# A change to a kernel

A Trainium2 kernel in Tile for eight cores. Each change is traced through the code before it is run; then its result is given, and at the end why.

## The inputs

From the reference program:

~~~python
kernel_name = 'mk_macaron_d1_jaxref_r4_6d1dfb'
~~~

The reference program's inputs, by name, type and shape, before any split over the cores:

~~~text
L0_attn_x: bfloat16 [4, 1024, 256]
L0_attn_proj_w: bfloat16 [2, 256, 1024]
L0_attn_proj_b: bfloat16 [2, 1024]
L0_attn_reto_w: bfloat16 [2, 256, 256]
L0_attn_reto_b: bfloat16 [2, 256]
L0_attn_ln1_g: bfloat16 [2, 256]
L0_attn_ln1_b: bfloat16 [2, 256]
L0_attn_ln2_g: bfloat16 [2, 256]
L0_attn_ln2_b: bfloat16 [2, 256]
L0_attn_ffn1_w: bfloat16 [2, 256, 1024]
L0_attn_ffn1_b: bfloat16 [2, 1024]
L0_attn_ffn2_w: bfloat16 [2, 1024, 256]
L0_attn_ffn2_b: bfloat16 [2, 256]
L0_attn_lnf_g: bfloat16 [256]
L0_attn_lnf_b: bfloat16 [256]
L0_ffn_router_w: bfloat16 [256, 16]
L0_ffn_router_bias: bfloat16 [16]
L0_ffn_expert_gate_w: bfloat16 [15, 256, 128]
L0_ffn_expert_up_w: bfloat16 [15, 256, 128]
L0_ffn_expert_down_w: bfloat16 [15, 128, 256]
L0_ffn_conv_w: bfloat16 [128, 256, 3]
L0_ffn_shared_up_w: bfloat16 [256, 128]
L0_ffn_shared_down_w: bfloat16 [128, 256]
~~~

## The kernel

This version passes the check below.

~~~python
import numpy as np
import concourse.bass as bass
import concourse.tile as tile
from concourse import mybir
from concourse.libnrt import PhysicalAddress, get_dma_mask_from_physical, logical_to_physical_core_id
F32 = mybir.dt.float32
BF = mybir.dt.bfloat16
F16 = mybir.dt.float16
ACT = mybir.ActivationFunctionType
ALU = mybir.AluOpType
AX = mybir.AxisListType
EPS = 1e-5
NE = 15
T = 256
NB = 3
DVE_EVERY = 2
AHEAD = 200
GROUP = [list(range(8))]
def input_shard_spec():
    return {"L0_attn_x": (("core_a", "core_b"), None, None)}
def _consts():
    head = np.arange(256) // 16
    gam = 1.0 - 2.0 ** (-5.0 - head.astype(np.float64))
    n = np.arange(T)
    def chan(a):
        return a.reshape(2, 128, -1).transpose(1, 0, 2).reshape(128, -1)
    gq = chan(gam[:, None] ** (n[None, :] - 128.0))
    gk = chan(gam[:, None] ** (128.0 - n[None, :]))
    g = np.concatenate([gq, gk], 1).astype(np.float32)
    p = np.arange(128)
    blk = (p[:, None] // 16 == p[None, :] // 16).astype(np.float64)
    pm = ((p[:, None] % 32) // 16 == (np.arange(32)[None, :] // 16)).astype(np.float64)
    ev = ((p // 16) % 2 == 0).astype(np.float64)[:, None]
    f = np.concatenate([ev, 1 - ev, pm, blk], 1).astype(np.float32)
    sel = np.zeros((16, NE, 128))
    for e in range(NE):
        sel[e, e, :] = 1.0
    sel = sel.reshape(16, NE * 128).astype(np.float16)
    r = np.zeros((2, 128, 12), np.float32)
    g256 = chan((gam ** 256)[:, None])
    for par in range(2):
        r[par, :, 0:2] = g256 if par else 0.0
        r[par, :, 2:4] = g256 ** 3 if par else g256
        r[par, :, 4:6] = g256 ** 2
        r[par, :, 6:8] = g256 if par else 0.0
        r[par, :, 8] = par
        r[par, :, 9] = 1 - par
        r[par, :, 10] = par
        r[par, :, 11] = 1.0
        r[par, 0:2, 11] = par
    return g, f, sel, r.reshape(2 * 128, 12)
def kernel(tc, ins, outs):
    nc = tc.nc
    g_np, f_np, s_np, r_np = _consts()
    g_d = nc.inline_tensor(g_np, name="c_g")
    f_d = nc.inline_tensor(f_np, name="c_f")
    s_d = nc.inline_tensor(s_np, name="c_s")
    r_d = nc.inline_tensor(r_np, name="c_r")
    x_d = ins["L0_attn_x"][0]
    out = outs[0]
    with (
        tc.sbuf_pool(name="const", bufs=1) as cp,
        tc.sbuf_pool(name="wts", bufs=1) as wp,
        tc.sbuf_pool(name="act", bufs=1) as ap,
        tc.sbuf_pool(name="work", bufs=3) as wk,
        tc.sbuf_pool(name="small", bufs=3) as sm,
        tc.psum_pool(name="ps", bufs=4) as ps,
    ):
        body = tc.block(name="body", schedule_with_timeline_sim=True)
        body.__enter__()
        vpid = nc.vector.partition_id()
        partner = (vpid // 2) * 2 + (1 - vpid % 2)
        dum = cp.tile([1, 2], F32, name="dum")
        nc.vector.memset(dum[:], 0.0)
        nc.scalar.activation(dum[:], dum[:], ACT.Silu)
        xb = [ap.tile([128, 2, 256], BF, name=f"xb{s}") for s in range(2)]
        xq = ap.tile([128, 2, 2, 256], BF, name="xq", tag="gathered1_B")
        nc.sync.dma_start(xq[:], x_d[0:2 * T, :].rearrange("(q t p) d -> p q t d", p=128, t=2))
        cf = cp.tile([128, f_np.shape[1]], F32, name="cf")
        nhalf = cp.tile([128, 4], F32, name="nhalf")[:]
        nc.gpsimd.memset(nhalf, -0.5)
        def on_diagonal(dt, name, op=ALU.is_equal):
            t = cp.tile([128, 128], dt, name=name)
            nc.gpsimd.memset(t[:], 1.0)
            nc.gpsimd.affine_select(t[:], t[:], pattern=[[1, 128]], compare_op=op, fill=0.0, base=0, channel_multiplier=-1)
            return t[:]
        ident32 = on_diagonal(F32, "ident32")
        ident = on_diagonal(F16, "ident")
        par = nc.sync.partition_id() % 2
        rw = wp.tile([128, 2, 16], BF, name="rw")
        nc.scalar.dma_start(rw[:], ins["L0_ffn_router_w"][:, :].rearrange("(p j) e -> p j e", j=2))
        xh = ap.tile([4, 256], BF, name="xh")
        nc.vector.tensor_copy(xb[0][:], xq[:, bass.ds(vpid % 2, 1), :, :].rearrange("p q t d -> p (q t) d"))
        nc.scalar.dma_start(xh[0:2, :], x_d[T - 2:T, :])
        gw = wp.tile([128, NE, 2, 128], BF, name="gw")
        uw = wp.tile([128, NE, 2, 128], BF, name="uw")
        dw = wp.tile([128, NE, 256], BF, name="dw")
        def load_experts(e0, e1):
            es = slice(e0, e1)
            nc.sync.dma_start(gw[:, es], ins["L0_ffn_expert_gate_w"][es].rearrange("e (p j) i -> p e j i", j=2))
            nc.sync.dma_start(uw[:, es], ins["L0_ffn_expert_up_w"][es].rearrange("e (p j) i -> p e j i", j=2))
            nc.sync.dma_start(dw[:, es], ins["L0_ffn_expert_down_w"][es].rearrange("e i h -> i e h"))
        load_experts(0, 2)
        rb = wp.tile([128, 16], BF, name="rb")
        nc.scalar.dma_start(rb[:], ins["L0_ffn_router_bias"][:].partition_broadcast(128))
        sel = cp.tile([16, NE, 128], F16, name="sel")
        nc.scalar.dma_start(sel[:], s_d[:, :].rearrange("p (e m) -> p e m", m=128))
        load_experts(2, 4)
        nc.sync.dma_start(xb[1][:], x_d[bass.ds(par * T + 2 * T, T), :].rearrange("(t p) d -> p t d", p=128))
        nc.sync.dma_start(xh[2:4, :], x_d[bass.ds(par * T + 2 * T - 2, 2), :])
        load_experts(4, 7)
        load_experts(7, 11)
        load_experts(11, 15)
        fac = cp.tile([128, 12], F32, name="fac")
        nc.sync.dma_start(fac[:], r_d[bass.ds(par * 128, 128), :])
        cw = ap.tile([128, 768], BF, name="cw", tag="gathered0_B")
        nc.sync.dma_start(cw[:], ins["L0_ffn_conv_w"][:, :, :].rearrange("i h k -> i (h k)"))
        suw = wp.tile([128, 2, 128], BF, name="suw")
        nc.sync.dma_start(suw[:], ins["L0_ffn_shared_up_w"][:, :].rearrange("(p j) i -> p j i", j=2))
        sdw = wp.tile([128, 256], BF, name="sdw")
        nc.sync.dma_start(sdw[:], ins["L0_ffn_shared_down_w"][:, :])
        ev = cf[:, 0:1]
        od = cf[:, 1:2]
        pmask = cf[:, 2:34]
        blk = cf[:, 34:162]
        vec = cp.tile([52, 128], BF, name="vec")
        row = 0
        vrow = {}
        for nm in ("ln1_g", "ln1_b", "ln2_g", "ln2_b"):
            nc.sync.dma_start(vec[row:row + 4, :], ins["L0_attn_" + nm][:, :].rearrange("l (j p) -> (l j) p", p=128))
            vrow[nm] = row
            row += 4
        for nm in ("proj_b", "ffn1_b"):
            nc.sync.dma_start(vec[row:row + 16, :], ins["L0_attn_" + nm][:, :].rearrange("l (j p) -> (l j) p", p=128))
            vrow[nm] = row
            row += 16
        nvec = row
        gg = cp.tile([128, 2, 2, T], F32, name="gg")
        nc.sync.dma_start(gg[:], g_d[:, :].rearrange("p (a j n) -> p a j n", a=2, j=2))
        nc.sync.dma_start(cf[:], f_d[:, :])
        pw, ow, f1w, f2w = [], [], [], []
        frow = cp.tile([128, 2 * 256], BF, name="frow")
        nc.vector.memset(frow[:], 0.0)
        for l in range(2):
            t = wp.tile([128, 2, 1024], BF, name=f"pw{l}")
            nc.sync.dma_start(t[:], ins["L0_attn_proj_w"][l].rearrange("(j p) n -> p j n", p=128))
            pw.append(t)
            nc.sync.dma_start(frow[0:1, l * 256:l * 256 + 256], ins["L0_attn_proj_b"][l:l + 1, 512:768])
            t = wp.tile([128, 2, 256], BF, name=f"ow{l}")
            nc.sync.dma_start(t[:], ins["L0_attn_reto_w"][l].rearrange("(j p) n -> p j n", p=128))
            ow.append(t)
            t = wp.tile([128, 2, 1024], BF, name=f"f1w{l}")
            nc.sync.dma_start(t[:], ins["L0_attn_ffn1_w"][l].rearrange("(j p) n -> p j n", p=128))
            f1w.append(t)
            t = wp.tile([128, 8, 256], BF, name=f"f2w{l}")
            nc.sync.dma_start(t[:], ins["L0_attn_ffn2_w"][l].rearrange("(j p) n -> p j n", p=128))
            f2w.append(t)
        obias = cp.tile([128, 4, 256], BF, name="obias")
        for l in range(2):
            nc.sync.dma_start(obias[:, 2 * l], ins["L0_attn_reto_b"][l:l + 1, :].rearrange("o d -> (o d)").partition_broadcast(128))
            nc.sync.dma_start(obias[:, 2 * l + 1], ins["L0_attn_ffn2_b"][l:l + 1, :].rearrange("o d -> (o d)").partition_broadcast(128))
        lnf = cp.tile([128, 2, 256], BF, name="lnf")
        nc.sync.dma_start(lnf[:, 0], ins["L0_attn_lnf_g"][:].partition_broadcast(128))
        nc.sync.dma_start(lnf[:, 1], ins["L0_attn_lnf_b"][:].partition_broadcast(128))
        identb = on_diagonal(BF, "identb")
        caus = on_diagonal(F16, "caus", ALU.is_ge)
        ones = cp.tile([128, 128], BF, name="ones")
        nc.vector.memset(ones[:], 0.0)
        nc.vector.memset(ones[0:1, :], 1.0)
        vpads = []
        for s in range(2):
            v = ap.tile([128, 2, 8, 64], F16, name=f"vpad{s}")
            nc.vector.memset(v[:], 0.0)
            vpads.append(v)
        cwT = wp.tile([128, 3, 2, 128], BF, name="cwT")
        vecT = cp.tile([128, nvec], F32, name="vecT")
        hbx = cp.tile([128, 16], F32, name="hbx")
        def prep_conv():
            for k in range(3):
                for j in range(2):
                    pt = ps.tile([128, 8, 128], BF, name="ptc", tag="accB", bufs=1)[:, 0]
                    nc.tensor.transpose(pt, cw[:].rearrange("p (h s) -> p h s", s=6)[:, :, j * 3 + k], identb)
                    nc.scalar.copy(cwT[:, k, j], pt)
        def prep_vec():
            pv0 = ps.tile([128, 1024], BF, name="pv0", tag="accB", bufs=1)[:, 0:nvec]
            nc.tensor.transpose(pv0, vec[:nvec, :], identb[0:nvec, 0:nvec])
            nc.vector.tensor_copy(vecT[:], pv0)
            nc.vector.tensor_scalar(hbx[:], vecT[:, vrow["proj_b"]:vrow["proj_b"] + 16], 0.5, None, op0=ALU.mult)
        def behind(inst, lead):
            tc.add_manual_dep(inst.ins, lead.ins.name, mybir.DependencyInfo(mybir.DependencyClass.NoSync, mybir.DependencyReason.DATA), reason="issue order")
        table = {"now": "silu", "silu": [], "gelu": []}
        def in_turn(kind, inst):
            if kind != table["now"]:
                table["now"] = kind
                table[kind] = []
            other = table["gelu" if kind == "silu" else "silu"]
            for o in other:
                behind(inst, o)
            table[kind].append(inst)
        def col(nm, i):
            return vecT[:, vrow[nm] + i:vrow[nm] + i + 1]
        hb = {}
        tal = {}
        own = {}
        def ahead(f):
            def g(*a, **k):
                with tc.high_priority(offset=AHEAD):
                    return f(*a, **k)
            return g
        class Stream:
            def __init__(self, s):
                self.s = s
                self.n = "AB"[s]
                self.x1 = self.at([128, 2, 256], F32, "x1")
                self.y = self.at([128, 2, 256], F32, "y")
            def at(self, shape, dt, name):
                return ap.tile(shape, dt, name=f"{name}_{self.n}", tag=f"{name}_{self.n}")
            def st(self, shape, dt, name, bufs=2):
                return sm.tile(shape, dt, name=f"{name}_{self.n}", tag=f"{name}_{self.n}", bufs=bufs)
            @ahead
            def stats(self, src, twice=False):
                mv = self.st([128, 2, 2], F32, "mv")
                n = 4 if twice else 2
                rs = self.st([128, 4], F32, "rs")[:, 0:n]
                ve = self.st([128, 4], F32, "ve")[:, 0:n]
                for t in range(2):
                    st = self.st([128, 6], F32, "bst", 4)
                    nc.vector.bn_stats(st[:], src[:, t])
                    nc.vector.bn_aggr(mv[:, t], st[:])
                nc.vector.tensor_scalar(ve[:, 0:2], mv[:, :, 1], EPS, None, op0=ALU.add)
                if twice:
                    nc.vector.tensor_scalar(ve[:, 2:4], mv[:, :, 1], 1.0 + EPS, EPS * EPS, op0=ALU.mult, op1=ALU.add)
                self.last_pow = nc.gpsimd.tensor_tensor(rs, ve, nhalf[:, 0:n], op=ALU.pow)
                return mv, rs
            @ahead
            def normalise(self, dst, src, mv, rs):
                nm = self.st([128, 2], F32, "nm")
                nc.vector.scalar_tensor_tensor(nm[:], mv[:, :, 0], -1.0, rs, op0=ALU.mult, op1=ALU.mult)
                nc.vector.tensor_scalar(dst[:, 0], src[:, 0], mv[:, 0, 0:1], rs[:, 0:1], op0=ALU.subtract, op1=ALU.mult)
                nc.scalar.activation(dst[:, 1], src[:, 1], ACT.Identity, bias=nm[:, 1:2], scale=rs[:, 1:2])
            @ahead
            def to_channels(self, xn, dst, g, b):
                pt = ps.tile([128, 2, 2, T], F16, name="pt", tag="acc" + self.n, bufs=1)
                for t in range(2):
                    for j in range(2):
                        nc.tensor.transpose(pt[:, 0, j, t * 128:(t + 1) * 128], xn[:, t, j * 128:(j + 1) * 128], ident)
                nc.scalar.activation(dst[:, 0], pt[:, 0, 0], ACT.Identity, bias=b(0), scale=g(0))
                nc.vector.tensor_scalar(dst[:, 1], pt[:, 0, 1], g(1), b(1), op0=ALU.mult, op1=ALU.add)
            @ahead
            def moe_in(self, xsrc, first):
                mv, rs = self.stats(xsrc)
                self.xn = xn = self.at([128, 2, 256], F32, "xn")
                if first and self.s == 0:
                    for t in range(2):
                        nc.vector.tensor_scalar(xn[:, t], xsrc[:, t], mv[:, t, 0:1], rs[:, t:t + 1], op0=ALU.subtract, op1=ALU.mult)
                else:
                    self.normalise(xn, xsrc, mv, rs)
                self.xnT = xnT = self.at([128, 2, 2 + T], F16, "xnT")
                self.xnL = xnL = self.at([128, 2, T], BF, "xnL")
                pt = ps.tile([128, 2, T], F32, name="ptf", tag="acc" + self.n, bufs=1)
                for t in range(2):
                    for j in range(2):
                        nc.tensor.transpose(pt[:, j, t * 128:(t + 1) * 128], xn[:, t].rearrange("p (c j) -> p c j", j=2)[:, :, j], ident32)
                nc.scalar.copy(xnT[:, :, 2:2 + T], pt[:])
                nc.vector.tensor_tensor(xnL[:], pt[:], xnT[:, :, 2:2 + T], op=ALU.subtract)
            def halo_send(self):
                hin = self.st([128, 4], F16, "hin", 1)
                nc.gpsimd.tensor_copy(hin[:].rearrange("p (j k) -> p j k", j=2), self.xnT[:, :, T:T + 2])
                hall = self.at([128, 8, 4], F16, "hall")
                with tc.collective(replica_groups=GROUP, shared_outs=[hall[:]], sems=1, stream=self.n) as cc:
                    (rv,) = cc.sems
                    inc = cc.remote_dma_broadcast_einops(hall[:], hin[:], remote_sem=rv, repeat="R p f -> S p R f")
                    cc.wait_inc(rv, inc, acquire=[hall[:]])
                hb[self.s] = hall
            def halo_recv(self):
                dst = self.xnT[:, :, 0:2]
                def slot(k):
                    return hb[k][:, bass.ds(partner, 1), :].rearrange("p r (j k) -> p (r j) k", j=2)
                if self.s == 0:
                    nc.vector.tensor_scalar(dst, slot(0), fac[:, 8:9], None, op0=ALU.mult)
                else:
                    ht = self.st([128, 2, 2], F32, "ht", 1)
                    nc.vector.tensor_scalar(ht[:], slot(0), fac[:, 9:10], None, op0=ALU.mult)
                    nc.vector.scalar_tensor_tensor(dst, slot(1), fac[:, 10:11], ht[:], op0=ALU.mult, op1=ALU.add)
            @ahead
            def router(self):
                lg_ps = ps.tile([128, 16, 2, 16], F32, name="lg_ps", tag="acc" + self.n, bufs=1)[:, 0]
                for t in range(2):
                    for j in range(2):
                        ts = slice(t * 128, (t + 1) * 128)
                        for k, xs in enumerate((self.xnT[:, j, 2 + t * 128:2 + (t + 1) * 128], self.xnL[:, j, ts])):
                            mm = nc.tensor.matmul(lg_ps[:, t], xs, rw[:, j], start=(t + j + k == 0), stop=(j + k == 2), skip_group_check=True)
                            if t + j + k == 0:
                                lead = mm
                            else:
                                behind(mm, lead)
                st = self.st
                lg = st([128, 2, 16], F32, "lg", 1)
                nc.vector.tensor_tensor(lg[:], lg_ps[:], rb[:].unsqueeze(1).to_broadcast([128, 2, 16]), op=ALU.add)
                m8 = st([128, 2, 8], F32, "m8", 1)
                for t in range(2):
                    nc.vector.max(m8[:, t], lg[:, t])
                ex = st([128, 2, 16], F32, "ex", 1)
                nc.vector.tensor_tensor(ex[:], lg[:], m8[:, :, 0:1].to_broadcast([128, 2, 16]), op=ALU.subtract)
                nc.scalar.activation(ex[:], ex[:], ACT.Tanh, scale=0.5)
                dn = st([128, 2, 16], F32, "dn", 1)
                nc.vector.tensor_scalar(dn[:], ex[:], -1.0, 1.0, op0=ALU.mult, op1=ALU.add)
                nc.vector.reciprocal(dn[:], dn[:])
                self.msk = msk = st([128, 2, 16], F32, "msk", 1)
                nc.vector.tensor_tensor(msk[:], lg[:], m8[:, :, 1:2].to_broadcast([128, 2, 16]), op=ALU.is_ge)
                zz = st([128, 2], F32, "zz", 1)
                nc.vector.tensor_reduce(zz[:], dn[:], axis=AX.X, op=ALU.add)
                nc.vector.tensor_scalar(zz[:], zz[:], 8.0, 1e-6, op0=ALU.subtract, op1=ALU.mult)
                nc.vector.scalar_tensor_tensor(msk[:].rearrange("p a b -> p (a b)"), dn[:].rearrange("p a b -> p (a b)"), 0.5, msk[:].rearrange("p a b -> p (a b)"), op0=ALU.subtract, op1=ALU.mult)
                s12 = st([128, 2], F32, "s12", 1)
                nc.vector.tensor_reduce(s12[:], msk[:], axis=AX.X, op=ALU.add)
                nc.vector.tensor_tensor(s12[:], zz[:], s12[:], op=ALU.add)
                nc.vector.reciprocal(s12[:], s12[:])
                nc.vector.tensor_tensor(msk[:], msk[:], s12[:].unsqueeze(2).to_broadcast([128, 2, 16]), op=ALU.mult)
                ct_ps = ps.tile([16, 2, T], F32, name="ct_ps", tag="acc" + self.n, bufs=1)[:, 0]
                for t in range(2):
                    nc.tensor.transpose(ct_ps[:, t * 128:(t + 1) * 128], msk[:, t], ident32)
                self.cT = ct = self.at([16, T], F16, "cT")
                nc.vector.tensor_copy(ct[:], ct_ps)
                if self.pe_bc < 8:
                    dr = tc.dram_tile([16, T], F16, name=f"ctd_{self.n}_{self.first}")
                    nc.sync.dma_start(dr[:], ct[:])
                    self.bc = self.at([128, NE + 1, T], F16, "big")
                    for e0 in range(0, NE, 5):
                        self.last_bc = nc.sync.dma_start(self.bc[:, e0:e0 + 5], dr[e0:e0 + 5, :].rearrange("e n -> (e n)").partition_broadcast(128).rearrange("p (e n) -> p e n", e=5))
            def gate_up(self, q):
                xnT = self.xnT
                gp = ps.tile([128, 2, T], F32, name="gp", tag=self.tag(), bufs=NB)
                up = ps.tile([128, 2, T], F32, name="up", tag=self.tag(), bufs=NB)
                for i in range(2):
                    e = 2 * q + i
                    if e < NE:
                        for j in range(2):
                            nc.tensor.matmul(gp[:, i], gw[:, e, j], xnT[:, j, 2:2 + T], start=(j == 0), stop=(j == 1), skip_group_check=True)
                        for j in range(2):
                            nc.tensor.matmul(up[:, i], uw[:, e, j], xnT[:, j, 2:2 + T], start=(j == 0), stop=(j == 1), skip_group_check=True)
                    else:
                        for m in range(6):
                            k, j = m // 2, m % 2
                            nc.tensor.matmul(gp[:, i], cwT[:, k, j], xnT[:, j, k:k + T], start=(m == 0), stop=(m == 5), skip_group_check=True)
                        for j in range(2):
                            nc.tensor.matmul(up[:, i], suw[:, j], xnT[:, j, 2:2 + T], start=(j == 0), stop=(j == 1), skip_group_check=True)
                sg = wk.tile([128, 2, T], self.sdt, name="sg", tag="sg" + self.n, bufs=2)
                in_turn("silu", nc.scalar.activation(sg[:], gp[:], ACT.Silu))
                h1 = wk.tile([128, 2, T], self.mdt, name="h1", tag="h1" + self.n, bufs=4 if self.s == 0 else 7)
                if self.s == 0 and not self.first:
                    uc = wk.tile([128, 2, T], F16, name="uc", tag="uc", bufs=2)
                    nc.scalar.copy(uc[:], up[:])
                    up = uc
                nc.vector.tensor_tensor(h1[:], up[:], sg[:], op=ALU.mult)
                return h1
            def down(self, q, h1, late=False):
                h2 = wk.tile([128, 2, T], F16, name="h2", tag="h2" + self.n)
                full = 2 * q + 1 < NE
                if q < self.pe_bc:
                    bc = ps.tile([128, 2, T], F32, name="bc", tag=self.tag(), bufs=NB)
                    for i in range(2 if full else 1):
                        nc.tensor.matmul(bc[:, i], sel[:, 2 * q + i], self.cT[:], start=True, stop=True, skip_group_check=True)
                else:
                    bc = self.bc[:, 2 * q:2 * q + 2]
                if full:
                    eng = nc.gpsimd if q in self.pool_q else nc.vector
                    eng.tensor_tensor(h2[:], bc[:, :], h1[:], op=ALU.mult)
                else:
                    nc.vector.tensor_tensor(h2[:, 0], bc[:, 0], h1[:, 0], op=ALU.mult)
                    nc.vector.tensor_copy(h2[:, 1], h1[:, 1])
                if late:
                    return h2
                for t in range(2):
                    self.add_up(q, h2, t)
            def add_up(self, q, h2, t):
                for i in range(2):
                    e = 2 * q + i
                    mm = nc.tensor.matmul(self.acc[:, t], h2[:, i, t * 128:(t + 1) * 128], dw[:, e] if e < NE else sdw[:], start=(e == 0 and t == 0), stop=(e == NE), skip_group_check=True)
                    if e == 0 and t == 0:
                        self.lead = mm
                    else:
                        behind(mm, self.lead)
            def residual(self, res):
                hc = self.st([128, 2], F32, "hc", 1)
                nc.gpsimd.tensor_scalar(hc[:], self.msk[:, :, 15], 0.5, None, op0=ALU.mult)
                self.r = r = self.at([128, 2, 256], F32, "r")
                for t in range(2):
                    nc.scalar.activation(r[:, t], self.xn[:, t], ACT.Identity, scale=hc[:, t:t + 1])
                    nc.gpsimd.tensor_tensor(r[:, t], r[:, t], res[:, t], op=ALU.add)
            def moe_out(self, dst):
                for t in range(2):
                    nc.vector.scalar_tensor_tensor(dst[:, t], self.acc[:, t], 0.5, self.r[:, t], op0=ALU.mult, op1=ALU.add)
            def tag(self):
                self.turn += 1
                alone = self.both and (self.first or not alive[0])
                return "mm" + ("AB"[self.turn % 2] if alone else self.n)
            def moe(self, xsrc, dst, first, pe_bc, mid=None):
                self.pe_bc = pe_bc
                self.first = first
                self.mdt = F16
                self.sdt = F32 if first else F16
                self.turn = 0
                self.pool_q = (1, 3, 5) if first and self.s == 1 else ()
                self.both = (self.s == 0) == first
                if not (first and self.s == 1):
                    self.moe_in(xsrc, first)
                if not first:
                    self.halo_send()
                yield
                h1s = {}
                self.router()
                self.acc = ps.tile([128, 2, 256], F32, name="acc", tag="acc" + self.n, bufs=1)
                for q in range(3):
                    h1s[q] = self.gate_up(q)
                    yield
                for q in range(3, 8):
                    if q == 5:
                        self.residual(xsrc)
                    if q == 3 and mid:
                        mid()
                    if q == 7 and not first:
                        self.halo_recv()
                    h1s[q] = self.gate_up(q)
                    self.down(q - 3, h1s[q - 3])
                    yield
                if dst is None:
                    h2s = {}
                    for q in range(5, 8):
                        h2s[q] = self.down(q, h1s[q], late=True)
                    for t in range(2):
                        for q in range(5, 8):
                            self.add_up(q, h2s[q], t)
                        nc.vector.scalar_tensor_tensor(self.ob[t][:], self.acc[:, t], 0.5, self.r[:, t], op0=ALU.mult, op1=ALU.add)
                    return
                for q in range(5, 8):
                    self.down(q, h1s[q])
                    yield
                self.moe_out(dst)
            def biased(self, i, at):
                yb = self.at([128, 2, 256], F32, "yb")
                for t in range(2):
                    behind(nc.gpsimd.tensor_tensor(yb[:, t], self.y[:, t], obias[:, i], op=ALU.add), at)
                return yb
            def attn(self, l):
                s, at, st, y = self.s, self.at, self.st, self.y
                lnx = at([128, 2, 256], F16, "lnx")
                lnT = at([128, 2, T], F16, "lnT")
                if l == 0:
                    mv, rs = self.stats(self.x1, twice=True)
                    self.normalise(lnx, self.x1, mv, rs[:, 2:4])
                    for t in range(2):
                        nc.vector.tensor_scalar(y[:, t], self.x1[:, t], mv[:, t, 0:1], rs[:, t:t + 1], op0=ALU.subtract, op1=ALU.mult)
                else:
                    mv, rs = self.stats(y)
                    self.normalise(lnx, y, mv, rs)
                rb_at = self.last_pow
                self.to_channels(lnx, lnT, lambda j: col("ln1_g", 2 * l + j), lambda j: col("ln1_b", 2 * l + j))
                yield
                kT = at([128, 2, T], F16, "kT")
                qT = at([128, 2, T], F16, "qT")
                qeo = at([128, 2, 2, T], F16, "qeo")
                ktok = at([128, 2, 256], F16, "ktok")
                gate = at([128, 2, T], F16, "gate")
                vpad = vpads[s]
                def projT(m0):
                    pp = ps.tile([128, 2, T], F32, name="pp", tag="mm" + self.n, bufs=NB)
                    for i in range(2):
                        for j in range(2):
                            nc.tensor.matmul(pp[:, i], pw[l][:, j, (m0 + i) * 128:(m0 + i + 1) * 128], lnT[:, j], start=(j == 0), stop=(j == 1), skip_group_check=True)
                    return pp
                pp = projT(2)
                for j in range(2):
                    nc.vector.scalar_tensor_tensor(kT[:, j], pp[:, j], col("proj_b", 8 * l + 2 + j), gg[:, 1, j], op0=ALU.add, op1=ALU.mult)
                pvv = ps.tile([128, 2, 256], F32, name="pvv", tag="mm" + self.n, bufs=NB)
                for t in range(2):
                    for j in range(2):
                        nc.tensor.matmul(pvv[:, t], lnT[:, j, t * 128:(t + 1) * 128], pw[l][:, j, 512:768], start=(j == 0), stop=False, skip_group_check=True)
                    nc.tensor.matmul(pvv[:, t], ones[:], frow[:, l * 256:l * 256 + 256], start=False, stop=True, skip_group_check=True)
                for t in range(2):
                    vsrc = pvv[:, t].rearrange("p (a i d) -> p a i d", a=8, i=2)
                    for i in range(2):
                        nc.scalar.copy(vpad[:, t, :, i * 48:i * 48 + 16], vsrc[:, :, i])
                pt = ps.tile([128, 2, 2, 256], F16, name="ptk", tag="acc" + self.n, bufs=1)[:, 0]
                for t in range(2):
                    for j in range(2):
                        nc.tensor.transpose(pt[:, t, j * 128:(j + 1) * 128], kT[:, j, t * 128:(t + 1) * 128], ident)
                nc.vector.tensor_copy(ktok[:], pt)
                us = ps.tile([128, 4, 2, 2, 32], F32, name="us", tag="acc" + self.n, bufs=1)[:, 0]
                lead = [None] * 4
                for t in range(2):
                    for u in range(t, 2):
                        for j in range(2):
                            for g in range(4):
                                cs = slice(j * 128 + g * 32, j * 128 + g * 32 + 32)
                                vv = vpad[:, t, j * 4 + g].rearrange("p (i d) -> p i d", i=4)[:, 0::3, :]
                                mm = nc.tensor.matmul(us[g * 32:(g + 1) * 32, u, j], ktok[:, t, cs], vv, start=lead[g] is None, stop=True, skip_group_check=True)
                                if lead[g] is None:
                                    lead[g] = mm
                                else:
                                    behind(mm, lead[g])
                rst = at([128, 2, 2, 32], F32, f"rst{l}")
                nc.vector.tensor_tensor(rst[:].rearrange("p t j c -> p (t j) c"), us.rearrange("p t j c -> p (t j) c"), pmask.unsqueeze(1).to_broadcast([128, 4, 32]), op=ALU.mult)
                own[l, s] = rst
                tall = at([128, 8, 64], F32, f"tall{l}")
                with tc.collective(replica_groups=GROUP, shared_outs=[tall[:]], sems=1, stream=self.n) as cc:
                    (rv,) = cc.sems
                    inc = cc.remote_dma_broadcast_einops(tall[:], rst[:, 1].rearrange("p a b -> p (a b)"), remote_sem=rv, repeat="R p f -> S p R f")
                    cc.wait_inc(rv, inc, acquire=[tall[:]])
                tal[l, s] = tall
                yield
                pp = projT(0)
                for j in range(2):
                    nc.vector.scalar_tensor_tensor(qT[:, j], pp[:, j], col("proj_b", 8 * l + j), gg[:, 0, j], op0=ALU.add, op1=ALU.mult)
                nc.vector.tensor_scalar(qeo[:, :, 0], qT[:], ev, None, op0=ALU.mult)
                nc.vector.tensor_scalar(qeo[:, :, 1], qT[:], od, None, op0=ALU.mult)
                def expand(src, name):
                    dst = at([128, 2, 128], F16, name)
                    for j in range(2):
                        nc.vector.tensor_tensor(dst[:, j].rearrange("p (a c) -> p a c", a=4), src[:, j:j + 1].to_broadcast([128, 4, 32]), blk.rearrange("p (a c) -> p a c", a=4), op=ALU.mult)
                    return dst
                ublk = expand(rst[:, 0], "ublk")
                yield
                ret = ps.tile([128, 2, T], F32, name="ret", tag="acc" + self.n, bufs=1)
                first = nc.tensor.matmul(ret[:, 0, 128:256], ublk[:, 0], qT[:, 0, 128:256], start=True, stop=False, skip_group_check=True)
                behind(nc.tensor.matmul(ret[:, 1, 128:256], ublk[:, 1], qT[:, 1, 128:256], start=False, stop=False, skip_group_check=True), first)
                for c in range(2):
                    yield
                    cs = slice(c * 128, (c + 1) * 128)
                    ssb = []
                    for g in range(4):
                        sp = ps.tile([128, 2, 2, 128], F32, name="sp", tag="mm" + self.n, bufs=NB)
                        gs = slice(g * 32, (g + 1) * 32)
                        for j in range(2):
                            last_sp = nc.tensor.matmul(sp[:, j], kT[gs, j, cs], qeo[gs, j, :, cs], start=(j == 0), stop=True, skip_group_check=True)
                        sb = wk.tile([128, 4, 128], F16, name="sb", tag="sb" + self.n, bufs=5)
                        if g % DVE_EVERY == 0:
                            nc.vector.tensor_tensor(sb[:], sp[:].rearrange("p a b n -> p (a b) n"), caus.unsqueeze(1).to_broadcast([128, 4, 128]), op=ALU.mult)
                        else:
                            nc.scalar.copy(sb[:], sp[:].rearrange("p a b n -> p (a b) n"))
                            nc.gpsimd.affine_select(sb[:], sb[:], pattern=[[0, 4], [1, 128]], compare_op=ALU.is_ge, fill=0.0, base=0, channel_multiplier=-1)
                        ssb.append(sb)
                    for g in range(4):
                        for j in range(2):
                            for v in range(2):
                                mm = nc.tensor.matmul(ret[g * 32:(g + 1) * 32, j, cs], vpad[:, c, j * 4 + g, v * 32:(v + 1) * 32], ssb[g][:, j * 2 + v], start=False, stop=False, skip_group_check=True)
                                behind(mm, first)
                                behind(mm, last_sp)
                yield
                pp = projT(6)
                xo = wk.tile([128, 2, T], F32, name="xo", tag="xo" + self.n, bufs=1)
                th = wk.tile([128, 2, T], F32, name="th", tag="th" + self.n, bufs=1)
                for j in range(2):
                    hb_j = hbx[:, 8 * l + 6 + j:8 * l + 7 + j]
                    nc.scalar.activation(th[:, j], pp[:, j], ACT.Tanh, bias=hb_j, scale=0.5)
                    nc.scalar.activation(xo[:, j], pp[:, j], ACT.Identity, bias=hb_j, scale=0.5)
                nc.vector.scalar_tensor_tensor(gate[:], th[:], 1.0, xo[:], op0=ALU.add, op1=ALU.mult)
                yield
                sin = st([128, 2, 32], F32, "sin", 1)
                def slot(k):
                    return tal[l, k][:, bass.ds(partner, 1), :].rearrange("p r f -> p (r f)")
                for j in range(2):
                    js = slice(j * 32, (j + 1) * 32)
                    if s == 0:
                        nc.vector.tensor_scalar(sin[:, j], slot(0)[:, js], fac[:, j:j + 1], None, op0=ALU.mult)
                    else:
                        nc.vector.tensor_scalar(sin[:, j], own[l, 0][:, 1, j], fac[:, 4 + j:5 + j], None, op0=ALU.mult)
                        nc.vector.scalar_tensor_tensor(sin[:, j], slot(0)[:, js], fac[:, 2 + j:3 + j], sin[:, j], op0=ALU.mult, op1=ALU.add)
                        nc.vector.scalar_tensor_tensor(sin[:, j], slot(1)[:, js], fac[:, 6 + j:7 + j], sin[:, j], op0=ALU.mult, op1=ALU.add)
                tblk = expand(sin, "tblk")
                for j in range(2):
                    behind(nc.tensor.matmul(ret[:, j], tblk[:, j], qT[:, j], start=False, stop=True, skip_group_check=True), first)
                yield
                retg = at([128, 2, T], F16, "retg")
                nc.vector.tensor_tensor(retg[:], ret[:], gate[:], op=ALU.mult)
                yb = self.biased(2 * l, rb_at)
                po = ps.tile([128, 2, 256], F32, name="po", tag="mm" + self.n, bufs=NB)
                for t in range(2):
                    for j in range(2):
                        nc.tensor.matmul(po[:, t], retg[:, j, t * 128:(t + 1) * 128], ow[l][:, j], start=(j == 0), stop=(j == 1), skip_group_check=True)
                for t in range(2):
                    nc.vector.tensor_tensor(y[:, t], yb[:, t], po[:, t], op=ALU.add)
                yield
                mv, rs = self.stats(y)
                lnx2 = at([128, 2, 256], F16, "lnx")
                self.normalise(lnx2, y, mv, rs)
                lnT2 = at([128, 2, T], F16, "lnT")
                self.to_channels(lnx2, lnT2, lambda j: col("ln2_g", 2 * l + j), lambda j: col("ln2_b", 2 * l + j))
                yield
                hT = at([128, 8, T], F16, "big")
                for m in range(0, 8, 2):
                    pp = ps.tile([128, 2, T], F32, name="pf", tag="mm" + self.n, bufs=NB)
                    for i in range(2):
                        for j in range(2):
                            nc.tensor.matmul(pp[:, i], f1w[l][:, j, (m + i) * 128:(m + i + 1) * 128], lnT2[:, j], start=(j == 0), stop=(j == 1), skip_group_check=True)
                    for i in range(2):
                        in_turn("gelu", nc.scalar.activation(hT[:, m + i], pp[:, i], ACT.Gelu, bias=col("ffn1_b", 8 * l + m + i)))
                yield
                yb = self.biased(2 * l + 1, self.last_pow)
                po = ps.tile([128, 2, 256], F32, name="po2", tag="acc" + self.n, bufs=1)
                for m in range(8):
                    for t in range(2):
                        mm = nc.tensor.matmul(po[:, t], hT[:, m, t * 128:(t + 1) * 128], f2w[l][:, m], start=(m == 0 and t == 0), stop=(m == 7), skip_group_check=True)
                        if m == 0 and t == 0:
                            lead = mm
                        else:
                            behind(mm, lead)
                with tc.high_priority(offset=AHEAD):
                    for t in range(2):
                        nc.vector.tensor_tensor(y[:, t], yb[:, t], po[:, t], op=ALU.add)
            @ahead
            def final_ln(self):
                x1, y = self.x1, self.y
                for t in range(2):
                    nc.gpsimd.tensor_tensor(x1[:, t], x1[:, t], lnf[:, 1], op=ALU.add)
                mv, rs = self.stats(y)
                z = self.at([128, 2, 256], F32, "xn")
                for t in range(2):
                    nc.vector.scalar_tensor_tensor(z[:, t], y[:, t], mv[:, t, 0:1], lnf[:, 0], op0=ALU.subtract, op1=ALU.mult)
                for t in range(2):
                    nc.vector.scalar_tensor_tensor(x1[:, t], z[:, t], rs[:, t:t + 1], x1[:, t], op0=ALU.mult, op1=ALU.add)
            def send_out(self):
                s = self.s
                every = self.at([128, 8, 512], BF, "big")
                with tc.collective(replica_groups=GROUP, shared_outs=[every[:]], sems=1, stream=self.n) as cc:
                    (rv,) = cc.sems
                    inc = cc.remote_dma_broadcast_einops(every[:], self.ob[:].rearrange("p t d -> p (t d)"), remote_sem=rv, repeat="R p f -> S p R f")
                    cc.wait_inc(rv, inc, acquire=[every[:]])
                for b in range(4):
                    eng = nc.sync if b % 2 == 0 else nc.scalar
                    st_ = eng.dma_start(
                        out[b, s * 512:(s + 1) * 512, :].rearrange("(h p) d -> p h d", p=128),
                        every[:, 2 * b:2 * b + 2].rearrange("p r (t d) -> p (r t) d", t=2),
                    )
                    if s == 0 and eng is nc.sync:
                        behind(st_, B.last_bc)
        A, B = Stream(0), Stream(1)
        alive = [True, True]
        def halos():
            st = sm.tile([4, 6], F32, name="hst", bufs=1)
            mv = sm.tile([4, 2], F32, name="hmv", bufs=1)
            nc.vector.bn_stats(st[:], xh[:])
            nc.vector.bn_aggr(mv[:], st[:])
            rs = sm.tile([4, 2], F32, name="hrs", bufs=1)
            nc.gpsimd.tensor_scalar(rs[:, 0:1], mv[:, 1:2], EPS, None, op0=ALU.add)
            nc.gpsimd.tensor_tensor(rs[:, 1:2], rs[:, 0:1], nhalf[0:4, 0:1], op=ALU.pow)
            nc.gpsimd.tensor_tensor(rs[:, 1:2], rs[:, 1:2], fac[0:4, 11:12], op=ALU.mult)
            xhn = sm.tile([4, 256], F16, name="xhn", bufs=1)
            nc.vector.tensor_scalar(xhn[:], xh[:], mv[:, 0:1], rs[:, 1:2], op0=ALU.subtract, op1=ALU.mult)
            pt = ps.tile([128, 128, 2, 4], F16, name="pth", tag="accB", bufs=1)[:, 0]
            for j in range(2):
                nc.tensor.transpose(pt[:, j], xhn[:].rearrange("p (c j) -> p c j", j=2)[:, :, j], ident[0:4, 0:4])
            nc.vector.tensor_copy(A.xnT[:, :, 0:2], pt[:, :, 0:2])
            nc.vector.tensor_copy(B.xnT[:, :, 0:2], pt[:, :, 2:4])
        def mid():
            B.moe_in(xb[1], True)
            halos()
            prep_conv()
            prep_vec()
        A.ob = A.at([128, 2, 256], BF, "ob")
        B.ob = [B.at([128, 256], BF, f"ob{t}") for t in range(2)]
        gathered = [B.at([128, 8, 256], BF, f"gathered{t}") for t in range(2)]
        def run(S):
            s = S.s
            yield from S.moe(xb[s], S.x1, True, 8 if s == 0 else 0, mid if s == 0 else None)
            for l in range(2):
                yield from S.attn(l)
            if s == 0:
                for t in range(2):
                    behind(nc.gpsimd.memset(gathered[t][:], 0.0), A.last_pow)
            S.final_ln()
            yield from S.moe(S.x1, S.ob[:] if s == 0 else None, False, 0 if s == 0 else 4)
            if s == 0:
                S.send_out()
        gens = [run(A), run(B)]
        steps = [0, 0]
        def step(i):
            if alive[i]:
                alive[i] = next(gens[i], "end") != "end"
                steps[i] += 1
        def until(i, n):
            while alive[i] and steps[i] < n:
                step(i)
        until(0, 7)
        while steps[0] < 35:
            step(0)
            step(1)
        until(1, 34)
        until(0, 35)
        while any(alive):
            step(0)
            step(1)
        body.__exit__(None, None, None)
        with tc.collective(replica_groups=GROUP, shared_outs=[g[:] for g in gathered], sems=2, stream="B") as cc:
            for arm in tc.SwitchCoreId([mybir.EngineType.Pool], n=512):
                rank = arm.logical % 8
                phys = [logical_to_physical_core_id(arm.logical - rank + r, arm.node_id_4) for r in range(8)]
                masks = [get_dma_mask_from_physical(p, phys[0]) for p in phys]
                to = PhysicalAddress.from_phys(phys[0], node_id=arm.node_id_4)
                if rank:
                    for t in range(2):
                        cc.remote_dma(gathered[t][:, rank], B.ob[t][:], remote_sem=cc.sems[t], pid=to.pnc, routing_id=to.rid, dma_engine_mask=masks[rank])
                else:
                    cc.wait_entry_barrier(synchronizes=[g[:] for g in gathered])
                    for t in range(2):
                        cc.wait_inc(cc.sems[t], sum(bin(m).count("1") for m in masks[1:]), acquire=[gathered[t][:]])
        def rows(b0, b1, h0, h1, t):
            o = out[b0:b1, 512:1024, :].rearrange("b (h t p) d -> p b h t d", h=2, t=2)
            return o[:, :, h0:h1, t]
        for t in range(2):
            nc.scalar.dma_start(out=rows(0, 1, 0, 1, t)[:, 0, 0], in_=B.ob[t][:])
        for t in range(2):
            g = gathered[t][:].rearrange("p (b h) d -> p b h d", h=2)
            nc.scalar.dma_start(out=rows(0, 1, 1, 2, t)[:, 0, 0], in_=g[:, 0, 1])
            for b in range(1, 4):
                nc.sync.dma_start(out=rows(b, b + 1, 0, 2, t)[:, 0], in_=g[:, b])
~~~

## The check

Each version is built for the chip and then run in the instruction-level simulator with its race detector on. The run must end, and the outputs must be finite and agree with the reference within bounds. A version can fail by a data race, a semaphore race, a deadlock, NaN or inf, wrong values, a read of memory that it has not written, or a refusal by the build. The simulator fills memory that was never written with NaN and refuses most reads of bytes that still belong to an earlier tile. Tile gives a tile its slot at its first write; tiles of one tag take their slots in the order in which the code first writes them, while other ready work may be reordered; a deadlock over slots is found when the kernel is built. The race detector takes semaphore waits and drains, with what follows from them, as order. Queue order serves between TensorE's matmuls and transposes, except in the row-tile case below; on another engine it does not order a compute instruction's write after an earlier compute instruction's read, whatever the distance. It also counts as data races, when nothing orders them, two engines on one PSUM bank and 32-partition quadrant, reads included; two matmuls from different row tiles of one tiling mode into one bank and quadrant; and two Pool instructions in which different Q7 cores both read or both write the same 16 partitions, the cores being counted from each operand's start partition. A wait on an engine's compute instruction covers its earlier compute instructions. Most reads of SBUF or PSUM bytes last written under another tensor's name are refused, padding included.

## Change 1, to the kernel above

~~~diff
--- before.py
+++ after.py
@@ -411,10 +411,11 @@
                 h1s = {}
                 self.router()
                 self.acc = ps.tile([128, 2, 256], F32, name="acc", tag="acc" + self.n, bufs=1)
-                for q in range(3):
+                late = 5 if dst is None else 3
+                for q in range(late):
                     h1s[q] = self.gate_up(q)
                     yield
-                for q in range(3, 8):
+                for q in range(late, 8):
                     if q == 5:
                         self.residual(xsrc)
                     if q == 3 and mid:
@@ -422,18 +423,18 @@
                     if q == 7 and not first:
                         self.halo_recv()
                     h1s[q] = self.gate_up(q)
-                    self.down(q - 3, h1s[q - 3])
+                    self.down(q - late, h1s[q - late])
                     yield
                 if dst is None:
                     h2s = {}
-                    for q in range(5, 8):
+                    for q in range(8 - late, 8):
                         h2s[q] = self.down(q, h1s[q], late=True)
                     for t in range(2):
-                        for q in range(5, 8):
+                        for q in range(8 - late, 8):
                             self.add_up(q, h2s[q], t)
                         nc.vector.scalar_tensor_tensor(self.ob[t][:], self.acc[:, t], 0.5, self.r[:, t], op0=ALU.mult, op1=ALU.add)
                     return
-                for q in range(5, 8):
+                for q in range(8 - late, 8):
                     self.down(q, h1s[q])
                     yield
                 self.moe_out(dst)
@@ -669,7 +670,7 @@
                 for t in range(2):
                     behind(nc.gpsimd.memset(gathered[t][:], 0.0), A.last_pow)
             S.final_ln()
-            yield from S.moe(S.x1, S.ob[:] if s == 0 else None, False, 0 if s == 0 else 4)
+            yield from S.moe(S.x1, S.ob[:] if s == 0 else None, False, 0 if s == 0 else 3)
             if s == 0:
                 S.send_out()
         gens = [run(A), run(B)]
~~~

### Trace

**Step 1. The hunks in order.**
- Hunk 1: `late = 5 if dst is None else 3` replaces the constant 3 in the first `gate_up` loop. It touches tags `h1`, `sg` and `mm`, and the step count of the generator.
- Hunk 1, second loop: `range(late, 8)`. It moves where `residual`, `mid` and `halo_recv` are met.
- Hunk 2: `self.down(q - late, h1s[q - late])` touches tag `h2`, the `sel` matmuls and `self.bc`.
- Hunk 2, tail: `range(8 - late, 8)` for the `late=True` calls, for `add_up` and for the ordinary tail. It touches tag `h2` and PSUM tile `acc`.
- Hunk 3: B's second `pe_bc` goes from 4 to 3. It touches the `mm` tag and indices of `self.bc`.

**Step 2. Who takes the new value?** There are three kinds of call. The first MoE of either stream passes `S.x1`, so `late` is 3. A's second passes `S.ob[:]`, so `late` is 3. B's second passes `None`, so `late` is 5. For `late` 3, `8 - late` is 5 and every loop is the old one. Only B's second MoE changes.

**Step 3. Are the conditional calls still met for B's second MoE?** The second loop runs q = 5, 6, 7. `if q == 5: self.residual(xsrc)` is met at the first trip. `if q == 3 and mid` is no longer reached, but `mid` is None there, since only A's first MoE gets it. `if q == 7 and not first: self.halo_recv()` is met at the last trip, before `gate_up(7)` reads columns 0 and 1 of `xnT` in its convolution. The yields are 5 + 3 = 8, as before (3 + 5), so the driver's `steps` counts keep their values. This closes.

**Step 4. Tag `h1B`.** `bufs=4 if self.s == 0 else 7` gives B 7 slots. Trips 0 to 4 write h1[0..4], five slots. At q = 5 h1[5] is written, then `down(0)` reads h1[0]. At q = 6 h1[6] fills the seventh slot and `down(1)` reads h1[1]. At q = 7 h1[7] needs h1[0]'s slot. Its reader is the multiply of `down(0)`, issued two trips earlier, which depends only on h1[0] and the PSUM `bc`. No cycle arises here.

**Step 5. `pe_bc` 3.** `if self.pe_bc < 8` still writes `self.bc` in three DMAs of 5 experts, indices 0 to 14. `down(0..2)` take the `sel` matmul into an `mm` tile. `down(3)` now reads `self.bc[:, 6:8]`, in range and written by the second and first DMAs (0..4, 5..9). `down(7)` has `full` false (15 < 15) and reads only index 14. `pool_q` is empty as `first` is false, so every multiply is on VectorE, in SBUF for q ≥ 3. Nothing unwritten is read.

**Step 6. Tag `h2B`, the count.** The line is `h2 = wk.tile([128, 2, T], F16, name="h2", tag="h2" + self.n)`, without `bufs`, so it takes the pool's value: `tc.sbuf_pool(name="work", bufs=3)`. Three slots.
- In the loop, `down(0)`, `down(1)`, `down(2)` each write one h2 and run `add_up` for both t at once, so those slots are freed by matmuls that need only their own h2.
- In the tail, `for q in range(8 - late, 8)` is now q = 3, 4, 5, 6, 7: five h2 tiles. Before, it was 5, 6, 7: three tiles, just the slot count.

So h2[3], h2[4], h2[5] take the three slots, and h2[6] needs that of h2[3].

**Step 7. When is h2[3] released?** Its readers are the `add_up(3, h2s[3], t)` matmuls, two per t, for t = 0 and t = 1. The last are those of t = 1. Could these run before h2[6] exists? They are traced after the whole t = 0 group and after
`nc.vector.scalar_tensor_tensor(self.ob[t][:], self.acc[:, t], 0.5, ...)` for t = 0.
Among TensorE instructions alone, a t = 1 matmul needs only `behind(mm, self.lead)`. So the question is whether the VectorE read between them is a real edge.

**Step 8. The edge.** `acc` is `[128, 2, 256]` F32: 2 × 256 × 4 = 2048 bytes per partition, exactly one bank. The Trainium skill on PSUM states that two engines on one bank and quadrant at one time collide, even on disjoint columns, so the guard must be by bank. Tile's dependency tracking works by bank for two engines within one tensor. The VectorE read of `acc[:, 0]` and the later matmuls into `acc[:, 1]` are such a pair: the t = 1 matmuls must wait for that read, though the columns differ.

**Step 9. The chain by hand.**
- The write of h2[6] waits for the release of h2[3].
- That release waits for `add_up(3, h2s[3], 1)`.
- This waits for the VectorE read of `acc[:, 0]` at t = 0, by bank.
- That read waits for all t = 0 matmuls, `add_up(6, h2s[6], 0)` among them.
- That matmul reads h2[6], which waits at the head of the chain.

The cycle closes. h2[7] likewise needs h2[4]'s slot. In the old form the tail held three tiles: h2[5], h2[6], h2[7] took slots freed by the matmuls of q = 2, 3, 4, all of which were traced before the tail and needed nothing from it.

**Step 10. Can reordering break it?** The first writes of one tag keep code order, so h2[6] cannot take another slot earlier; h2[4] and h2[5] too have t = 1 readers after the same VectorE read. No priority changes this, and engine choice is fixed by `nc.vector` and `nc.tensor`. The cycle is present on every schedule.

**Step 11. The remaining places.** `mm` tiles: `gate_up(3)` and `gate_up(4)` run before any `bc` matmul, and each `gp`/`up` is freed by the SiLU and the multiply into h1, which has room (step 4). Tags `sg` (2 slots) and `accB` keep their order: `acc` is allocated after `router`, as before. SBUF sizes do not grow. No semaphore or collective line changes.

**Step 12. Weighing.** The fault met first is the slot cycle on `h2B`: five tiles held across the t loop with three slots, tied by the bank-level read of `acc[:, 0]`. It is certain on every schedule and would be found as the kernel is built. No race or value fault is found beside it. The forecast is a deadlock.

Verdict before the run: it deadlocks (chance of passing: 4 in 100).

### Result

The version deadlocked.

~~~text
concourse.bass_interp.DeadlockException: Deadlock detected!
Tile h2_2448 (needed by I-2449, InstTensorTensor from kernel.py::368) is waiting for a slot of tag 'h2B' of pool 'work' (bufs=3); all of that tag's slots are held by h2_2442, h2_2444, h2_2446.
If the tiles on a line above must be live at the same time, raise bufs= for their tag or give some of them another tag.
Core 0, ins I-2451, InstTensorTensor from kernel.py::370 deadlocked waiting for instruction I-2449, InstTensorTensor from kernel.py::368 to start in instruction I-2451
Core 0, ins I-2452, InstTensorCopy from kernel.py::371 deadlocked waiting for instruction I-2449, InstTensorTensor from kernel.py::368 to start in instruction I-2452
Core 0, ins I-2459, InstMatmult from kernel.py::379 deadlocked waiting for instruction I-2449, InstTensorTensor from kernel.py::368 to complete in instruction I-2459
Core 0, ins I-2460, InstMatmult from kernel.py::379 deadlocked waiting for instruction I-2449, InstTensorTensor from kernel.py::368 to complete in instruction I-2460
Core 0, ins I-2460, InstMatmult from kernel.py::379 deadlocked waiting for instruction I-2459, InstMatmult from kernel.py::379 to start in instruction I-2460
Core 0, ins I-2461, InstMatmult from kernel.py::379 deadlocked waiting for instruction I-2451, InstTensorTensor from kernel.py::370 to complete in instruction I-2461
Core 0, ins I-2461, InstMatmult from kernel.py::379 deadlocked waiting for instruction I-2460, InstMatmult from kernel.py::379 to start in instruction I-2461
Core 0, ins I-2462, InstMatmult from kernel.py::379 deadlocked waiting for instruction I-2452, InstTensorCopy from kernel.py::371 to complete in instruction I-2462
Core 0, ins I-2463, InstTensorScalarPtr from kernel.py::435 deadlocked waiting f
~~~

## Trying a fix

Steps 6 to 9 found this. `h2_2442`, `h2_2444` and `h2_2446` are h2[3], h2[4], h2[5]; `h2_2448`, written by I-2449, is h2[6]. I-2459 and I-2460 are its t = 0 matmuls. The repair must supply five live slots for B's `h2` tag.

~~~diff
--- before.py
+++ after.py
@@ -356,5 +356,5 @@
                 return h1
             def down(self, q, h1, late=False):
-                h2 = wk.tile([128, 2, T], F16, name="h2", tag="h2" + self.n)
+                h2 = wk.tile([128, 2, T], F16, name="h2", tag="h2" + self.n, bufs=3 + 2 * self.s)
                 full = 2 * q + 1 < NE
                 if q < self.pe_bc:
~~~

B gets five slots, so h2[3] to h2[7] are all live across the t loop; h2[5] to h2[7] reuse slots whose matmuls were traced before the tail. A keeps three. Two more tiles cost 2048 bytes per partition; a hand count of the pools gives about 206 KB before and 208 KB after, under the usable space of about 208 KiB. The tight total is the main risk; no second cycle shows on h1B or the mm tags. Chance of passing: 87 in 100.

The patched version passed the check.

The run confirms that five slots for B's `h2` tag break the cycle and that SBUF holds the two extra tiles; the byte totals in the forecast stay hand counts, and the patched version was not run on a chip. The patch cures the fault for the check. It keeps `late` 5 and `pe_bc` 3 whole, adds no order, and gives up 2048 bytes per partition. The one edited line serves every caller, so no other place needs mending. That the repair "must supply five live slots" for the tag is too strong: the message also names a second tag for some of the tiles, which was not run.

## Why change 1 failed

The rule comes from the message and the pool's declaration: tiles of one tag that are live together need a slot each, and `h2` inherited `bufs=3` from pool `work`. Before the change the tail's `range(5, 8)` kept exactly three tiles for the t loop, and the slots they took were freed by matmuls traced before the tail. The bank-level edge was there too, but no first write of an h2 tile depended on it.

On a chip. The build stops while the instructions are being ordered, so no program exists and nothing reaches a chip.

The trace in hindsight. The forecast was right, and by the real cause: steps 6 to 9 decided it, and they hold in the count of tiles and in the cycle.

Step 5 is false in one place: `self.bc[:, 6:8]` is said to be "written by the second and first DMAs". Entries 6 and 7 lie in 5 to 9, so the second DMA alone writes them.

Step 7 is too narrow where it says that among TensorE instructions a t = 1 matmul "needs only `behind(mm, self.lead)`". The message shows I-2460 and I-2461, both t = 0 matmuls, each waiting for the matmul before it on the same half of `acc` to start, so that call is not the only source of edges among these matmuls. Step 6 is too narrow in the same way where it says that the matmuls of the loop "need only their own h2": they too carry the edge to `self.lead` and add to the same halves of `acc`.

Step 4 says that the multiply of `down(0)` "depends only on h1[0] and the PSUM `bc`". It also writes an h2 tile and so needs an `h2B` slot. That slot is freed by matmuls traced before it, so no cycle arises there.

Step 8 rests on bank tracking that the printed part of the message does not show; the stop itself shows that the t = 1 matmuls did not release a slot. The patched version passes with `late` 5 and `pe_bc` 3 in place, so neither hides a second fault that the check finds.

To carry over. When a loop is lengthened that collects tiles of one tag before any of them can be released, count the tiles against the tag's `bufs`, its own or the pool's, and check whether the last reader of a held tile waits, for instance by data, by issue order among matmuls or through a PSUM bank shared with another engine, for work that needs a tile still without a slot.
